# A change to a kernel

A Trainium2 kernel in raw Bass. Each change is traced through the code before it is run; then its result is given, and at the end why.

## The inputs

From the reference program:

~~~python
kernel_name = 'mk_vit_tower_d1_tok_img768_r4_67b490'
~~~

The reference program's inputs, by name, type and shape:

~~~text
x: float32 [64, 3, 128, 128]
L0_tok_conv_w: float32 [192, 3, 16, 16]
L0_tok_conv_b: float32 [192]
L0_tok_wq: float32 [192, 192]
L0_tok_bq: float32 [192]
L0_tok_wk: float32 [192, 192]
L0_tok_bk: float32 [192]
L0_tok_wv: float32 [192, 192]
L0_tok_bv: float32 [192]
L0_tok_wo: float32 [192, 192]
L0_tok_bo: float32 [192]
L0_attn_ln_gamma: float32 [192]
L0_attn_ln_beta: float32 [192]
L0_attn_uv_W: float32 [192, 896]
L0_attn_uv_b: float32 [896]
L0_attn_gamma_qk: float32 [2, 128]
L0_attn_beta_qk: float32 [2, 128]
L0_attn_w_rel: float32 [255]
L0_attn_o_W: float32 [384, 192]
L0_attn_o_b: float32 [192]
L0_ffn_Wr: float32 [8, 192]
L0_ffn_W1: float32 [8, 768, 192]
L0_ffn_b1: float32 [8, 768]
L0_ffn_W2: float32 [8, 192, 768]
L0_ffn_b2: float32 [8, 192]
L0_ffn_sW1: float32 [768, 192]
L0_ffn_sb1: float32 [768]
L0_ffn_sW2: float32 [192, 768]
L0_ffn_sb2: float32 [192]
~~~

## The kernel

This version passes the check below. Parts that the changes do not touch are left out, as marked.

~~~python
from contextlib import ExitStack
import concourse.bass as bass
from concourse import mybir
F32 = mybir.dt.float32
F32R = mybir.dt.float32r
I32 = mybir.dt.int32
U32 = mybir.dt.uint32
ALU = mybir.AluOpType
ACT = mybir.ActivationFunctionType
AX = mybir.AxisListType
P = 128
B, CH, IMG, PATCH = 64, 3, 128, 16
EMB, HEADS = 192, 12
L = (IMG // PATCH) ** 2
T = B * L
HD = EMB // HEADS
PAIRS = HEADS // 2
GT = 512
G = T // GT
SUB = GT // P
NT = T // P
KP = CH * PATCH * PATCH // P
RING = 3
HC = EMB // 2
TAIL = EMB - P
REST = 97
E_GAU, S_GAU = 384, 128
EC = E_GAU // P
NE, TOPK = 8, 2
HID = 4 * EMB
HK = HID // P
SLOT = 2 * P
SLOTS = (T * TOPK) // SLOT + NE - 1
ROW = EMB + 2
VH = HD + 1
EPS = 1e-5
# ... lines 37 to 59 stand in the diff
        eng.wait_ge(sem, n)
def apart(eng, passed):
    eng.sem_inc(passed, 1)
class Packed:
    def __init__(self, sb, name, cols):
        self.hi = sb(name + "_hi", [P, cols], F32R)
        self.lo = sb(name + "_lo", [P, cols], F32R)
        self.both = sb(name + "_both", [P, cols], F32R)
        self.rest = sb(name + "_rest", [REST, cols], F32R)
# ... lines 69 to 76 left out
def round_weights(act, w, raw, done):
    act.activation(w.hi[:], raw[0], ACT.Copy).then_inc(done, 1)
    act.activation(w.both[:], raw[1], ACT.Copy).then_inc(done, 1)
    act.activation(w.rest[:], raw[2][0:REST], ACT.Copy).then_inc(done, 1)
def rest_of_weights(dve, w, raw, rounded, done):
    dve.wait_ge(rounded, 1)
    dve.tensor_tensor(w.lo[:], raw[0], w.hi[:].bitcast(F32), ALU.subtract).then_inc(done, 1)
# ... lines 84 to 107 stand in the diff
        return scope.enter_context(nc.semaphore(name))
    w_conv_hi = sb("w_conv_hi", [P, KP, EMB], F32R)
    w_conv_lo = sb("w_conv_lo", [P, KP, EMB], F32R)
# ... lines 111 to 120 left out
    w_gau = sb("w_gau_sb", [P, EC, EMB])
    b_gau = sb("b_gau_sb", [P, EMB])
    w_route = sb("w_route_sb", [P, 2, NE])
    rope_tab = sb("rope_tab", [P, 3, 2, L])
    minus_half = sb("minus_half", [P, SUB])
    eps = sb("eps", [P, SUB])
    one = sb("one", [P, SUB])
    minus_one = sb("minus_one", [P, SUB])
# ... lines 129 to 158 left out
    gated = sb("gated", [P, EC, GT])
    h2 = sb("h2", [P, SUB, EMB])
# ... lines 161 to 168 stand in the diff
    pads_in, shared_in = sem("pads_in"), sem("shared_in")
# ... lines 170 to 180 left out
    rows_set, rows_copied = sem("rows_set"), sem("rows_copied")
# ... lines 182 to 189 left out
    rope_1_ready, rope_2_half, rope_2_ready, rope_ready = sem("rope_1_ready"), sem("rope_2_half"), sem("rope_2_ready"), sem("rope_ready")
# ... lines 191 to 198 stand in the diff
    w_conv_raw = probs[:].rearrange("p s a h k -> p (s a h k)")[:, 0:KP * EMB].rearrange("p (c n) -> p c n", n=EMB)
    patch_weights = [(w_conv_raw, d["w_conv"]), (b_conv, d["b_conv"])]
    qkv_weights = [(t, d["w_qkv"][:, i]) for i, t in enumerate(qkv_raw)]
    weights = [(t, d["w_uv"][:, i]) for i, t in enumerate(uv_raw)]
    weights += [
# ... lines 204 to 218 stand in the diff
    def cut(j):
        return slice(P, EMB) if j else slice(0, P)
# ... lines 221 to 238 left out
    def _(sp):
# ... lines 240 to 247 left out
        sp.dma_start(b_gau[:], d["b_gau"].broadcast_to([P, EMB])).then_inc(weights_in, 16)
        def load_patches(g):
            sp.wait_ge(patches_split, KP * g)
            sp.dma_start(patches, d["patches"][bass.ds(g, 1)].rearrange("a p c t -> p (a c) t")).then_inc(patches_in, 16)
        def store_h2(g):
# ... lines 253 to 283 stand in the diff
        cleared = [q_b[:], k_a[:], k_b[:], v_ones[:]]
        ones = [att_t[HC:HC + 1, :, 0, :]]
        ones += [v_ones[64 * i:64 * i + 64, :, :, i, HD::VH] for i in range(2)]
# ... lines 287 to 293 stand in the diff
            pool.memset(biased[rows], value).then_inc(rows_set, 1)
# ... lines 295 to 320 left out
        def rope_second(g):
# ... lines 322 to 326 left out
            pool.tensor_tensor(by_image(rope_2), by_image(rope_2), table(2), ALU.add).then_inc(rope_2_ready, 1)
        def coef2_of(g):
            pool.wait_ge(var2_ready, g + 1)
            least(pool, x3_ready, SUB * g)
            pool.tensor_tensor(coef2[:, 1, :], coef2[:, 0, :], minus_half[:], ALU.pow).then_inc(coef2_step, 1)
            pool.wait_ge(coef2_step, 2 * g + 1)
# ... lines 333 to 340 stand in the diff
        def front(g):
            coef1(g)
# ... lines 343 to 349 stand in the diff
    def _(act):
        def round_patches(g, chunks=(0, KP)):
# ... lines 352 to 419 left out
        def x3_t_out(g, j):
            act.wait_ge(x3_turned, 2 * g + j + 1)
            least(act, route_done, 2 * g)
            least(act, x3_t_kept, 32 * g)
            n = TAIL if j else P
# ... lines 425 to 431 stand in the diff
                               bias=coef2[:, 2, s:s + 1]).then_inc(x3_ready, 1)
        def front(g):
# ... lines 434 to 462 left out
            probs_t_out(g + 1, 0)
# ... lines 464 to 475 stand in the diff
# ... lines 476 to 518 left out
# ... lines 519 to 524 stand in the diff
# ... lines 525 to 529 left out
        act.wait_ge(const_ready, N_CONST)
# ... lines 531 to 548 left out
    def _(pe):
# ... lines 550 to 597 left out
        def turn_probs(g, s):
            pe.wait_ge(exp_done, SUB * g + s + 1)
            for a in range(PAIRS):
                out = psum[:, score_banks(s) + a // 3, P * (a % 3):P * (a % 3) + P]
                m = pe.transpose(out, probs[:, s % 2, a].rearrange("p i k -> p (i k)"), ident)
            m.then_inc(probs_turned, 1)
        def pv(g, s):
            pe.wait_ge(probs_t_act, SUB * g + s + 1)
# ... lines 606 to 611 stand in the diff
# ... lines 612 to 687 left out
        def route(g, subtiles):
            pe.wait_ge(x3_t_ready, 2 * g + 2)
            for s in subtiles:
                for j in range(2):
# ... lines 692 to 697 stand in the diff
# ... lines 698 to 733 left out
        def both(g, more):
# ... lines 735 to 738 left out
# ... lines 739 to 744 stand in the diff
# ... lines 745 to 800 left out
# ... lines 801 to 806 stand in the diff
# ... lines 807 to 838 left out
    def _(dve):
# ... lines 840 to 879 left out
        def shift(g, s):
            dve.wait_ge(scores_done, SUB * g + s + 1)
            x = psum[:, score_banks(s):score_banks(s) + 2, 0:PAIRS * L].rearrange("p i (a k) -> p i a k", k=L)
            top = row_max[:, s % 2, :, :]
# ... lines 884 to 910 left out
        def moments1_end(g, stat_base):
            dve.wait_ge(stat_step, stat_base + 4)
            apart(dve, dve_passed)
            for s in range(SUB):
                ins = dve.bn_aggr(mean_var1[:, s, :], stats1[:, s, :]).then_inc(stat_step, 1)
# ... lines 916 to 923 left out
        def silu(g, k):
            bank, cols = (6 + k % 2, 512) if k < 5 else (6 + k % 2, E_GAU)
            dve.wait_ge(tanh_ready, 9 * g + k + 1)
            if k == 1:
                least(dve, rope_2_half, g)
            if k == 5:
                least(dve, kv_done, EC * g)
            dest = base[:, k, :] if k < 2 else u_t[:, k - 2, :] if k < 5 else v_nat[:, k - 5, :]
            dve.scalar_tensor_tensor(dest, tanh[:, k % 3, 0:cols], 1.0, psum[:, bank, 0:cols], ALU.add, ALU.mult)\
               .then_inc(silu_ready, 1)
# ... lines 934 to 963 left out
        def moments2(g, stat_base):
# ... lines 965 to 969 left out
            apart(dve, dve_passed)
# ... lines 971 to 973 left out
# ... lines 974 to 980 stand in the diff
# ... lines 981 to 1007 left out
            silu(g, 4)
# ... lines 1009 to 1023 stand in the diff
            silu(b, 8)
# ... lines 1025 to 1061 left out
            silu(g, 4)
# ... lines 1063 to 1073 stand in the diff
            h2_out(g, 0)
# ... lines 1075 to 1078 left out
        dve.tensor_tensor(w_conv_lo[:], w_conv_raw, w_conv_hi[:].bitcast(F32), ALU.subtract).then_inc(w_conv_split, 1)
        split_patches(0)
        dve.wait_ge(const_ready, N_CONST)
        rest_of_weights(dve, w_qkv, qkv_raw, qkv_hi, qkv_lo)
# ... lines 1083 to 1088 stand in the diff
        shift(0, 1)
        probs_t_out(0, 0)
        probs_t_out(0, 1)
        normalise(0, 0)
# ... lines 1093 to 1106 stand in the diff
    ws2_hi = sb("ws2_hi", [P, HK, EMB], F32R)
    ws2_lo = sb("ws2_lo", [P, HK, EMB], F32R)
    h_t = sb("h_t", [P, 2, HK, SLOT])
# ... lines 1110 to 1112 left out
    h2_in, out_rows = (h_t_flat[:, 3 * HID + HS * EMB * i:3 * HID + HS * EMB * (i + 1)].rearrange("p (s e) -> p s e", e=EMB)
                       for i in range(2))
    bs2 = sb("bs2_sb", [P, EMB])
    x3_in = sb("x3_in", [P, 2, HT])
# ... lines 1117 to 1141 stand in the diff
    x3t_in, shared_in, b2_in, w2_in, h2_loaded = sem("x3t_in"), sem("shared_in"), sem("b2_in"), sem("w2_in"), sem("h2_loaded")
# ... lines 1143 to 1145 left out
    ones_ready, mask_ready, ranks_done, route_step = sem("ones_ready"), sem("mask_ready"), sem("ranks_done"), sem("route_step")
# ... lines 1147 to 1154 stand in the diff
    w1_main_in, w1_tail_in, w1_hi, w1_lo = sem("w1_main_in"), sem("w1_tail_in"), sem("w1_hi"), sem("w1_lo")
# ... lines 1156 to 1158 left out
    tokens_ready, added, pool_passed = sem("tokens_ready"), sem("added"), sem("pool_passed")
    SHARED_LOADS = 16 * 2
    HALVES = 2 * G
    RANKS = 6
# ... lines 1163 to 1185 left out
    def _(sp):
# ... lines 1187 to 1190 left out
        def load_h2(g, half):
            sp.dma_start(h2_in, d["h2"][bass.ds(g, 1), :, HS * half:HS * half + HS, :].rearrange("a p s e -> p (a s) e")).then_inc(h2_loaded, 16)
        def load_w1_main(e):
            sp.dma_start(w1_raw[0], d["w1"][bass.ds(e, 1), :, 0, :].rearrange("a p n -> p (a n)")).then_inc(w1_main_in, 16)
        def load_w1_tail(e):
# ... lines 1196 to 1202 stand in the diff
        load_h2(0, 0)
        sp.dma_start(b2[:].rearrange("p e n -> p (e n)"), d["b2"].broadcast_to([P, NE * EMB])).then_inc(b2_in, 16)
        def store(h):
            sp.wait_ge(shared_ready, HS * h + HS)
            sp.dma_start(d["out"][bass.ds(HT * h, HT), :].rearrange("(s p) e -> p s e", p=P), out_rows).then_inc(out_stored, 16)
# ... lines 1208 to 1229 left out
        def group(g, more):
            first = isinstance(g, int) and g == 0
# ... lines 1232 to 1239 stand in the diff
        with sp.Fori(0, (SLOTS - 1) // 2) as i:
# ... lines 1241 to 1245 left out
            load(2 * i + 3, 1)
# ... lines 1247 to 1283 stand in the diff
            apart(pool, pool_passed)
            pool.tensor_copy(meta[:, bass.ds(s, 1)].rearrange("p a j w -> p (a j) w"), x_slot[:, par, :, EMB:ROW]).then_inc(meta_ready, 1)
        def add_rows(s, par, half):
# ... lines 1287 to 1302 left out
    def _(act):
# ... lines 1304 to 1317 left out
        def w1_tail_hi(e):
            act.wait_ge(w1_tail_in, 32 * (e + 1))
            act.activation(expert_part(w1.rest, e), w1_raw[2][0:REST], ACT.Copy).then_inc(w1_hi, 1)
            act.activation(expert_part(w1.both, e), w1_raw[1], ACT.Copy).then_inc(w1_hi, 1)
        def group(g, more):
            hs_hi_out(2 * g, 0)
            x_hi_out(2 * g + 1)
# ... lines 1325 to 1331 stand in the diff
            if more:
# ... lines 1333 to 1339 stand in the diff
        act.activation(ws2_hi[:], ws2_raw, ACT.Copy).then_inc(shared_hi, 1)
# ... lines 1341 to 1382 left out
    def _(pe):
# ... lines 1384 to 1401 left out
        def group(g, more):
# ... lines 1403 to 1407 left out
            ys(2 * g, 0)
# ... lines 1409 to 1422 stand in the diff
        def turn_x(s, par, half):
            pe.wait_ge(x_slot_in[par], 16 * (half + 1))
# ... lines 1425 to 1449 left out
        def step(s, par, half):
            before = expert(s - 1)
# ... lines 1452 to 1458 left out
        pe.wait_ge(table_ready, 1)
        slots(pe, step)
# ... lines 1461 to 1475 stand in the diff
            dve.tensor_tensor(x3_t.lo[:], x3_in[:, 0, :], x3_t.hi[:].bitcast(F32), ALU.subtract).then_inc(x_lo, 1)
            dve.tensor_tensor(x3_t.both[TAIL:P], x3_in[0:TAIL, 1, :], x3_t.both[0:TAIL].bitcast(F32), ALU.subtract).then_inc(x_lo, 1)
# ... lines 1478 to 1503 left out
        dve.tensor_scalar(bs2[:], bs2[:], 0.1 * TOPK, None, ALU.mult).then_inc(bias_scaled, 1)
        dve.wait_ge(shared_hi, 4)
# ... lines 1506 to 1559 stand in the diff
# ... lines 1560 to 1562 left out
        def group(g, more):
# ... lines 1564 to 1573 left out
            if not more:
# ... lines 1575 to 1584 stand in the diff
        def x_lo_of_slot(s):
            dve.wait_ge(x_t_hi, 3 * s + 3)
            least(dve, h_done, HK // 2 * s)
            dve.tensor_tensor(x3_t.lo[:], psum[:, 0, 0:SLOT], x3_t.hi[:].bitcast(F32), ALU.subtract).then_inc(x_t_lo, 1)
            dve.tensor_tensor(x3_t.both[TAIL:P], psum[0:TAIL, 0, SLOT:2 * SLOT], x3_t.both[0:TAIL].bitcast(F32), ALU.subtract).then_inc(x_t_lo, 1)
# ... lines 1590 to 1623 left out
def lay_out(x):
# ... lines 1625 to 1642 left out
    patches = a["x"].reshape(G, B // G, CH, side, PATCH, side, PATCH).transpose(0, 2, 4, 6, 1, 3, 5)
    patches = patches.reshape(G, KP, P, GT).transpose(0, 2, 1, 3)
# ... lines 1645 to 1659 left out
    w_route = np.zeros((P, 2, NE), np.float32)
# ... lines 1661 to 1671 left out
    rel = a["L0_attn_w_rel"][np.where(inside, m - n + L - 1, 0)]
    rel_bias = np.where(inside, rel, np.float32(-1e30))
    head_mask = np.zeros((P, 2), np.float32)
# ... lines 1675 to 1684 stand in the diff
    w = dict(
        patches=patches, w_conv=w_conv, b_conv=columns(a["L0_tok_conv_b"]), w_qkv=w_qkv, head_mask=head_mask,
        w_o=w_o, w_uv=w_uv, ln_gamma=ln_gamma, ln_beta=ln_beta,
        qk_gain=pair_up(gq), qk_shift=pair_up(bqk), rope=rope, rel_bias=rel_bias,
        w_gau=a["L0_attn_o_W"].reshape(EC, P, EMB).transpose(1, 0, 2), b_gau=a["L0_attn_o_b"][None],
        w_route=w_route, w1=w1, w2=w2, b2=a["L0_ffn_b2"].reshape(1, -1),
        ws1=packed(a["L0_ffn_sW1"].T, a["L0_ffn_sb1"]), ws2=a["L0_ffn_sW2"].T.reshape(HK, P, EMB).transpose(1, 0, 2),
        bs2=a["L0_ffn_sb2"][None], consts=consts.astype(np.float32), pad_rows=pad_rows, token_ids=token_ids,
# ... lines 1693 to 1701 left out
~~~

## The check

Each version is built for the chip and then run in the instruction-level simulator with its race detector on. The run must end, and the outputs must be finite and agree with the reference within bounds. A version can fail by a data race, a semaphore race, a deadlock, NaN or inf, wrong values, a read of memory that it has not written, or a refusal by the build. The simulator fills memory that was never written with NaN and refuses most reads of bytes that still belong to an earlier tile.

## Change 1, to the kernel above

~~~diff
--- before.py
+++ after.py
@@ -37,23 +37,23 @@
 FAR = 3e38
 WUV = 2 * E_GAU + 2 * S_GAU
 HT, HS = GT // 2, SUB // 2
-QUARTERS = 4
-QT = NT // QUARTERS
+REGION = T
+PIECE = REGION // G
 def declare(nc):
     shapes = dict(
         patches=[G, P, KP, GT], w_conv=[P, KP, EMB], b_conv=[P, 2], w_qkv=[P, 3, 3 * EMB],
         head_mask=[P, 2], w_o=[HC + 1, 2, EMB], w_uv=[P, 3, WUV], ln_gamma=[P, 3], ln_beta=[P, 2, REST],
         qk_gain=[P, 2, 2], qk_shift=[P, 2, 2], rope=[P, 2, L], rel_bias=[P, P], w_gau=[P, EC, EMB],
         b_gau=[1, EMB], w_route=[P, 2, NE], w1=[NE, P, 3, HID], w2=[P, NE, HK, EMB], b2=[1, NE * EMB],
-        ws1=[P, 3, HID], ws2=[P, HK, EMB], bs2=[1, EMB], consts=[P, 2 * P + NE + SLOTS + 1],
+        ws1=[P, 3, HID], ws2=[P, HK, EMB], bs2=[1, EMB], consts=[P, 2 * P + 2 * NE + SLOTS + 1],
     )
     d = {k: nc.dram_tensor(k, s, F32, kind="ExternalInput").ap() for k, s in shapes.items()}
-    d["pad_rows"] = nc.dram_tensor("pad_rows", [SLOT, ROW], F32, kind="ExternalInput").ap()
+    d["pad_rows"] = nc.dram_tensor("pad_rows", [PIECE, ROW], F32, kind="ExternalInput").ap()
     d["token_ids"] = nc.dram_tensor("token_ids", [P, NT], F32, kind="ExternalInput").ap()
     d["out"] = nc.dram_tensor("out", [T + SLOT, EMB], F32, kind="ExternalOutput").ap()
     d["x3t"] = nc.dram_tensor("x3t", [G, P, 2, GT], F32, kind="Internal").ap()
     d["h2"] = nc.dram_tensor("h2_of_groups", [G, P, SUB, EMB], F32, kind="Internal").ap()
-    d["slot_rows"] = nc.dram_tensor("slot_rows", [(SLOTS + 1) * SLOT, ROW], F32, kind="Internal").ap()
+    d["slot_rows"] = nc.dram_tensor("slot_rows", [NE * REGION + SLOT, ROW], F32, kind="Internal").ap()
     return d
 def least(eng, sem, n):
     if not isinstance(n, int) or n > 0:
@@ -84,24 +84,88 @@
     dve.wait_ge(rounded, 3)
     dve.tensor_tensor(w.rest[0:TAIL], raw[2][0:TAIL], w.rest[0:TAIL].bitcast(F32), ALU.subtract).then_inc(done, 1)
     dve.tensor_tensor(w.rest[REST - 1:REST], raw[2][REST - 1:REST], w.rest[REST - 1:REST].bitcast(F32), ALU.subtract).then_inc(done, 1)
+class Routes:
+    def __init__(self, keep):
+        self.rows_of_x = None
+        self.logits = keep("logits", [P, SUB, NE])
+        self.chosen = keep("chosen", [P, TOPK, SUB, NE])
+        self.place = keep("place", [P, SUB, NE])
+        self.by_k = keep("by_k", [P, TOPK, SUB, NE])
+        self.mask = keep("mask", [P, SUB, NE])
+        self.top = keep("top", [P, TOPK, SUB])
+        self.at_expert = keep("at_expert", [P, SUB])
+        self.gap = keep("gap", [P, SUB])
+        self.gate = keep("gate", [P, 3, SUB])
+        self.before = keep("before", [P, SUB + 1, NE])
+        self.rows_f = keep("rows_f", [P, TOPK, SUB])
+        self.rows = keep("rows", [P, TOPK, SUB], U32)
+        self.token_ids = keep("token_ids_sb", [P, NT])
+class Chain:
+    def __init__(self, eng, sem, done):
+        self.eng, self.sem, self.done = eng, sem, done
+    def __call__(self, ins):
+        self.done = self.done + 1
+        ins.then_inc(self.sem, 1)
+        self.eng.wait_ge(self.sem, self.done)
+def by_token(x):
+    return x.unsqueeze(1).broadcast_to([P, SUB, NE])
+def by_expert(x):
+    return x.unsqueeze(2).broadcast_to([P, SUB, NE])
+def pick(dve, link, r, iota, k):
+    link(dve.tensor_reduce(r.top[:, k, :], r.logits[:], AX.X, ALU.max))
+    link(dve.tensor_tensor(r.place[:], r.logits[:], by_expert(r.top[:, k, :]), ALU.is_lt))
+    link(dve.scalar_tensor_tensor(r.place[:], r.place[:], float(NE), by_token(iota), ALU.mult, ALU.add))
+    link(dve.tensor_reduce(r.at_expert[:], r.place[:], AX.X, ALU.min))
+    link(dve.tensor_tensor(r.chosen[:, k], by_token(iota), by_expert(r.at_expert[:]), ALU.is_equal))
+def pick_first(dve, link, r, iota):
+    pick(dve, link, r, iota, 0)
+    link(dve.scalar_tensor_tensor(r.logits[:], r.chosen[:, 0], -FAR, r.logits[:], ALU.mult, ALU.add))
+def pick_second(dve, link, r, iota, gap_ready, mask_ready):
+    pick(dve, link, r, iota, 1)
+    dve.tensor_tensor(r.gap[:], r.top[:, 1, :], r.top[:, 0, :], ALU.subtract).then_inc(gap_ready, 1)
+    dve.tensor_tensor(r.mask[:], r.chosen[:, 0], r.chosen[:, 1], ALU.add).then_inc(mask_ready, 1)
+def place_tokens(dve, link, r, ranks, totals, ranks_read):
+    for t in range(SUB):
+        link(dve.tensor_tensor(r.before[:, t + 1, :], r.before[:, t, :], totals[:, t, :], ALU.add))
+    dve.tensor_tensor(r.place[:], ranks, r.before[:, 0:SUB, :], ALU.add).then_inc(ranks_read, 1)
+def rows_and_gates(dve, link, r, ranks_read, n_read, rows_ready, gates_ready):
+    dve.wait_ge(ranks_read, n_read)
+    link(dve.tensor_tensor(r.by_k[:], r.chosen[:], r.place[:].unsqueeze(1).broadcast_to([P, TOPK, SUB, NE]), ALU.mult))
+    link(dve.tensor_reduce(r.rows_f[:], r.by_k[:], AX.X, ALU.add))
+    dve.tensor_copy(r.rows[:], r.rows_f[:]).then_inc(rows_ready, 1)
+    link(dve.tensor_copy(r.before[:, 0, :], r.before[:, SUB, :]))
+    link(dve.tensor_scalar(r.gap[:], r.gate[:, 2, :], 1.0, None, ALU.add))
+    link(dve.reciprocal(r.gate[:, 0, :], r.gap[:]))
+    dve.tensor_tensor(r.gate[:, 1, :], r.gate[:, 2, :], r.gate[:, 0, :], ALU.mult).then_inc(gates_ready, 1)
+LINKS = 6 + 5 + 4 + 5
+def count_ranks(pe, psum, r, tri, ones, done):
+    flat = r.mask[:].rearrange("p t e -> p (t e)")
+    pe.matmul(psum[:, 0:SUB * NE], tri, flat, start=True, stop=True)
+    pe.matmul(psum[:, SUB * NE:2 * SUB * NE], ones, flat, start=True, stop=True).then_inc(done, 1)
+def send_rows(pool, d, r, sent):
+    for k in range(TOPK):
+        for t in range(SUB):
+            pool.indirect_dma_start(out=d["slot_rows"], out_offset=bass.IndirectOffsetOnAxis(ap=r.rows[:, k, t:t + 1], axis=0),
+                                    in_=r.rows_of_x[:, k, t, :], in_offset=None).then_inc(sent, 16)
 def build_program(nc, d):
     with ExitStack() as whole:
         def keep(name, shape, dt=F32):
             return whole.enter_context(nc.sbuf_tensor(name, shape, dt))
         psum = whole.enter_context(nc.psum_tensor("psum", [P, 8, 512], F32))
-        w2_flat = keep("w2_sb", [P, max(NE * HK * EMB, NT * ROW + KP * GT)])
-        w2 = w2_flat[:, 0:NE * HK * EMB].rearrange("p (e c n) -> p e c n", c=HK, n=EMB)
-        x3_all = w2_flat[:, 0:NT * ROW].rearrange("p (t w) -> p t w", w=ROW)
-        patches = w2_flat[:, NT * ROW:NT * ROW + KP * GT].rearrange("p (c t) -> p c t", t=GT)
-        ws1_raw = [w2_flat[:, NT * ROW + HID * i:NT * ROW + HID * i + HID] for i in range(3)]
-        logits_all = keep("logits_all", [P, NT, NE])
-        consts = keep("consts_sb", [P, 2 * P + NE + SLOTS + 1])
+        w2_flat = keep("w2_sb", [P, NE * HK * EMB])
+        w2 = w2_flat[:].rearrange("p (e c n) -> p e c n", c=HK, n=EMB)
+        patches = w2_flat[:, 0:KP * GT].rearrange("p (c t) -> p c t", t=GT)
+        ws1_raw = [w2_flat[:, HID * i:HID * i + HID] for i in range(3)]
+        r = Routes(keep)
+        r.rows_of_x = w2_flat[:, NE * HK * EMB - TOPK * SUB * ROW:].rearrange("p (k t w) -> p k t w", k=TOPK, w=ROW)
+        all_ones = keep("all_ones", [P, P])
+        consts = keep("consts_sb", [P, 2 * P + 2 * NE + SLOTS + 1])
         ident = consts[:, 0:P]
         with ExitStack() as scope:
-            front_and_back(nc, d, scope, psum, x3_all, patches, ws1_raw, logits_all, consts, ident)
+            front_and_back(nc, d, scope, psum, patches, ws1_raw, r, all_ones, consts, ident)
         with ExitStack() as scope:
-            experts(nc, d, scope, psum, w2, x3_all, ws1_raw, logits_all, consts, ident)
-def front_and_back(nc, d, scope, psum, x3_all, patches, ws1_raw, logits_all, consts, ident):
+            experts(nc, d, scope, psum, w2, ws1_raw, r, all_ones, consts, ident)
+def front_and_back(nc, d, scope, psum, patches, ws1_raw, r, all_ones, consts, ident):
     def sb(name, shape, dt=F32):
         return scope.enter_context(nc.sbuf_tensor(name, shape, dt))
     def sem(name):
@@ -161,8 +225,12 @@
     stats2 = sb("stats2", [P, SUB, 6])
     mean_var2 = sb("mean_var2", [P, SUB, 2])
     coef2 = sb("coef2", [P, 3, SUB])
-    x3 = sb("x3", [P, SUB, EMB])
+    x3 = r.rows_of_x[:, 0, :, 0:EMB]
     x3_t = gated[:, 0:2]
+    tri, iota = consts[:, P:2 * P], consts[:, 2 * P:2 * P + NE]
+    region_starts = consts[:, 2 * P + NE:2 * P + 2 * NE]
+    ranks = psum[:, 4, 448:448 + SUB * NE].rearrange("p (t e) -> p t e", e=NE)
+    totals = psum[:, 4, 448 + SUB * NE:512].rearrange("p (t e) -> p t e", e=NE)
     weights_in, patch_weights_in, qkv_in = sem("weights_in"), sem("patch_weights_in"), sem("qkv_in")
     patches_in = sem("patches_in")
     first_patches_in = [sem(f"first_patches_in{i}") for i in range(KP // 2)]
@@ -191,8 +259,13 @@
     biased_ready, kern_ready, gated_ready = sem("biased_ready"), sem("kern_ready"), sem("gated_ready")
     h2_ready, var2_ready, coef2_ready, x3_ready, x3_t_ready = sem("h2_ready"), sem("var2_ready"), sem("coef2_ready"), sem("x3_ready"), sem("x3_t_ready")
     logits_read, coef2_step = sem("logits_read"), sem("coef2_step")
-    dve_passed, pe_passed = sem("dve_passed"), sem("pe_passed")
-    h2_kept, x3_kept, x3_t_kept = sem("h2_kept"), sem("x3_kept"), sem("x3_t_kept")
+    dve_passed, pe_passed, pool_passed = sem("dve_passed"), sem("pe_passed"), sem("pool_passed")
+    h2_kept, x3_t_kept = sem("h2_kept"), sem("x3_t_kept")
+    gap_ready, gap_exp, mask_ready = sem("gap_ready"), sem("gap_exp"), sem("mask_ready")
+    route_step, ranks_done, ranks_read = sem("route_step"), sem("ranks_done"), sem("ranks_read")
+    rows_ready, gates_ready, x_copied, sent = sem("rows_ready"), sem("gates_ready"), sem("x_copied"), sem("sent")
+    before_set = sem("before_set")
+    SENT = 16 * TOPK * SUB
     qkv_raw = [v_nat[:].rearrange("p s e -> p (s e)")[:, 3 * EMB * i:3 * EMB * i + 3 * EMB] for i in range(2)]
     qkv_raw.append(u_t[:].rearrange("p c t -> p (c t)")[:, 0:3 * EMB])
     uv_raw = [t[:].rearrange("p q t -> p (q t)") for t in (base, rope_1, rope_2)]
@@ -204,15 +277,16 @@
         (head_mask, d["head_mask"]),
         (w_o, d["w_o"]), (gamma, d["ln_gamma"]), (beta, d["ln_beta"]),
         (qk_gain, d["qk_gain"]), (qk_shift, d["qk_shift"]), (rope, d["rope"]), (rel_bias, d["rel_bias"]),
-        (w_gau, d["w_gau"]), (w_route, d["w_route"]), (consts, d["consts"]),
+        (w_gau, d["w_gau"]), (w_route, d["w_route"]), (consts, d["consts"]), (r.token_ids, d["token_ids"]),
     ]
     N_WEIGHTS = len(weights) + 1
     ALL_WEIGHTS = 16 * N_WEIGHTS
     N_FOLDS = 13
-    N_CONST = 11
+    N_CONST = 12
     def peeled(eng, first, both, last):
         first(0)
-        with eng.Fori(1, G - 1) as g:
+        both(1, True)
+        with eng.Fori(2, G - 1) as g:
             both(g, True)
         both(G - 1, False)
         last(G - 1)
@@ -253,31 +327,36 @@
             sp.wait_ge(h2_ready, 2 * g + 2)
             sp.dma_start(d["h2"][bass.ds(g, 1)].rearrange("a p s e -> p (a s) e"), h2[:]).then_inc(h2_kept, 16)
         def store_x3(g):
-            sp.wait_ge(x3_ready, SUB * g + SUB)
-            sp.dma_start(x3_all[:, bass.ds(SUB * g, SUB), 0:EMB], x3[:]).then_inc(x3_kept, 16)
             sp.wait_ge(x3_t_ready, 2 * g + 2)
             for j, n in ((0, P), (1, TAIL)):
                 sp.dma_start(d["x3t"][bass.ds(g, 1), 0:n, j, :].rearrange("a p t -> p (a t)"), x3_t[0:n, j, :]).then_inc(x3_t_kept, 16)
+        def fill_pads(g):
+            regions = d["slot_rows"][0:NE * REGION, :].rearrange("(e p) w -> e p w", p=REGION)
+            piece = regions[:, bass.ds(PIECE * g, PIECE), :].rearrange("e (a p) w -> a e (p w)", a=16)
+            pads = d["pad_rows"].rearrange("(a p) w -> a (p w)", a=16).unsqueeze(1).broadcast_to([16, NE, PIECE // 16 * ROW])
+            sp.wait_ge(pads_in, 16 * g + 16)
+            sp.dma_start(piece, pads).then_inc(pads_in, 16)
         load_patches(1)
-        sp.dma_start(d["slot_rows"].rearrange("(s p) w -> s p w", p=SLOT),
-                     d["pad_rows"].unsqueeze(0).broadcast_to([SLOTS + 1, SLOT, ROW])).then_inc(pads_in, 16)
-        sp.dma_start(x3_all[:, :, EMB + 1:EMB + 2], d["token_ids"].unsqueeze(2),
-                     allow_slow_non_contiguous=True).then_inc(pads_in, 16)
+        sp.dma_start(d["slot_rows"][NE * REGION:, :].rearrange("(a p) w -> a (p w)", a=16),
+                     d["pad_rows"][0:SLOT, :].rearrange("(a p) w -> a (p w)", a=16)).then_inc(pads_in, 16)
+        fill_pads(0)
         load_patches(2)
         with sp.Fori(0, G - 3) as g:
             store_h2(g)
             load_patches(g + 3)
+            fill_pads(g + 1)
             store_x3(g)
+        fill_pads(G - 2)
+        fill_pads(G - 1)
         sp.wait_ge(patches_split, KP * G)
         for i, t in enumerate(ws1_raw):
             sp.dma_start(t, d["ws1"][:, i]).then_inc(shared_in, 16)
         with sp.Fori(G - 3, G) as g:
             store_h2(g)
             store_x3(g)
-        sp.wait_ge(pads_in, 32)
+        sp.wait_ge(pads_in, 16 * G + 16)
         sp.wait_ge(shared_in, 48)
         sp.wait_ge(h2_kept, 16 * G)
-        sp.wait_ge(x3_kept, 16 * G)
         sp.wait_ge(x3_t_kept, 32 * G)
     @block.gpsimd
     def _(pool):
@@ -287,7 +366,7 @@
         for n, tile in enumerate(cleared + ones):
             pool.memset(tile, 0.0 if n < len(cleared) else 1.0).then_inc(const_ready, 1)
             pool.wait_ge(const_ready, n + 1)
-        for n, (tile, value) in enumerate(((minus_half, -0.5), (eps, EPS), (one, 1.0), (minus_one, -1.0))):
+        for n, (tile, value) in enumerate(((minus_half, -0.5), (eps, EPS), (one, 1.0), (minus_one, -1.0), (all_ones, 1.0))):
             pool.memset(tile[:], value).then_inc(const_ready, 1)
             pool.wait_ge(const_ready, len(cleared + ones) + n + 1)
         for n, (rows, value) in enumerate(((slice(TAIL, REST), 0.0), (slice(TAIL, TAIL + 1), 1.0), (slice(REST - 1, REST), 1.0))):
@@ -333,8 +412,24 @@
             pool.tensor_tensor(coef2[:, 2, :], coef2[:, 1, :], mean_var2[:, :, 0], ALU.mult).then_inc(coef2_step, 1)
             pool.wait_ge(coef2_step, 2 * g + 2)
             pool.tensor_tensor(coef2[:, 2, :], coef2[:, 2, :], minus_one[:], ALU.mult).then_inc(coef2_ready, 1)
+        def dispatch(g):
+            pool.wait_ge(x3_ready, SUB * g + SUB)
+            apart(pool, pool_passed)
+            pool.tensor_copy(r.rows_of_x[:, 1, :, 0:EMB], x3).then_inc(x_copied, 1)
+            ids = r.token_ids[:, bass.ds(SUB * g, SUB)].unsqueeze(1).broadcast_to([P, TOPK, SUB])
+            pool.tensor_copy(r.rows_of_x[:, :, :, EMB + 1], ids).then_inc(x_copied, 1)
+            pool.wait_ge(rows_ready, g + 1)
+            pool.wait_ge(gates_ready, g + 1)
+            apart(pool, pool_passed)
+            pool.tensor_copy(r.rows_of_x[:, :, :, EMB], r.gate[:, 0:TOPK, :]).then_inc(x_copied, 1)
+            pool.wait_ge(x_copied, 3 * g + 3)
+            pool.wait_ge(pads_in, 16 * g + 32)
+            apart(pool, pool_passed)
+            send_rows(pool, d, r, sent)
         def both(g, more):
             add_b_gau(g - 1)
+            if not isinstance(g, int) or g > 1:
+                dispatch(g - 2)
             coef1(g)
             coef2_of(g - 1)
             rope_second(g)
@@ -343,7 +438,9 @@
             rope_second(g)
         def back(g):
             add_b_gau(g)
+            dispatch(g - 1)
             coef2_of(g)
+            pool.wait_ge(sent, SENT * (G - 1))
         pool.wait_ge(weights_in, ALL_WEIGHTS)
         peeled(pool, front, both, back)
     @block.scalar
@@ -425,7 +522,7 @@
             act.activation(x3_t[0:n, j, :], psum[0:n, 5, :], ACT.Copy).then_inc(x3_t_ready, 1)
         def x3_out(g):
             act.wait_ge(coef2_ready, g + 1)
-            least(act, x3_kept, 16 * g)
+            least(act, sent, SENT * g)
             least(act, x3_turned, 2 * g)
             for s in range(SUB):
                 act.activation(x3[:, s, :], h2[:, s, :], ACT.Identity, scale=coef2[:, 1, s:s + 1],
@@ -464,12 +561,17 @@
             tanh_of(g, 3)
             probs_t_out(g + 1, 1)
             tanh_of(g, 4)
+        def gate_exp(g):
+            act.wait_ge(gap_ready, g + 1)
+            act.activation(r.gate[:, 2, :], r.gap[:], ACT.Exp).then_inc(gap_exp, 1)
         def both(g, more):
             b = g - 1
             residual(b)
             exp(g, 2)
             att_t_out(g, 0)
             tanh_of(b, 5)
+            if not isinstance(g, int) or g > 1:
+                gate_exp(g - 2)
             h1_out(g, 0)
             if more:
                 round_patches(g + 1, (0, 2))
@@ -519,6 +621,7 @@
             tanh_of(g, 4)
         def back(g):
             residual(g)
+            gate_exp(g - 1)
             for k in range(5, 9):
                 tanh_of(g, k)
             x3_out(g)
@@ -606,6 +709,8 @@
             pe.wait_ge(probs_t_dve, SUB * g + s + 1)
             if s > 0:
                 pe.wait_ge(att_ready, 2 * (SUB * g + s))
+            if s == 2:
+                least(pe, ranks_read, g - 1)
             for a in range(PAIRS):
                 m = mm(psum[:, 4, 4 * VH * a:4 * VH * a + 4 * VH], probs_t[:, s % 2, a, :],
                        v_ones[:, s, a, :, :].rearrange("p i e -> p (i e)"), True, True)
@@ -692,6 +797,9 @@
                     k = TAIL if j else P
                     m = mm(psum[:, 5, NE * s:NE * s + NE], x3_t[0:k, j, P * s:P * s + P], w_route[0:k, j, :], j == 0, j == 1)
             m.then_inc(route_done, 1)
+        def rank(g):
+            pe.wait_ge(mask_ready, g + 1)
+            count_ranks(pe, psum[:, 4, 448:512], r, tri, all_ones[:], ranks_done)
         def front(g):
             turn_att(g, 0)
             scores(g, 3)
@@ -739,6 +847,8 @@
             proj(g, 0)
             gqk(b)
             turn_att(g, 1)
+            if not isinstance(g, int) or g > 1:
+                rank(g - 2)
             uv(b, 6)
             proj(g, 1)
             turn_probs(g, 2)
@@ -801,6 +911,7 @@
         def back(g):
             uv(g, 5)
             gqk(g)
+            rank(g - 1)
             for k in range(6, 9):
                 uv(g, k)
             for c in range(EC):
@@ -974,7 +1085,20 @@
             dve.tensor_scalar(coef2[:, 0, :], mean_var2[:, :, 1], EPS, None, ALU.add).then_inc(var2_ready, 1)
         def logits_out(g):
             dve.wait_ge(route_done, 2 * g + 2)
-            dve.tensor_copy(logits_all[:, bass.ds(SUB * g, SUB), :], psum[:, 5, 0:SUB * NE].rearrange("p (s e) -> p s e", e=NE)).then_inc(logits_read, 1)
+            dve.tensor_copy(r.logits[:], psum[:, 5, 0:SUB * NE].rearrange("p (s e) -> p s e", e=NE)).then_inc(logits_read, 1)
+        def route_first(g):
+            dve.wait_ge(logits_read, g + 1)
+            pick_first(dve, Chain(dve, route_step, LINKS * g), r, iota)
+        def route_second(g):
+            least(dve, ranks_done, g)
+            pick_second(dve, Chain(dve, route_step, LINKS * g + 6), r, iota, gap_ready, mask_ready)
+        def route_places(g):
+            dve.wait_ge(ranks_done, g + 1)
+            place_tokens(dve, Chain(dve, route_step, LINKS * g + 11), r, ranks, totals, ranks_read)
+        def route_rows(g):
+            least(dve, sent, SENT * g)
+            dve.wait_ge(gap_exp, g + 1)
+            rows_and_gates(dve, Chain(dve, route_step, LINKS * g + 15), r, ranks_read, g + 1, rows_ready, gates_ready)
         def front(g):
             normalise(g, 1)
             shift(g, 3)
@@ -1009,15 +1133,22 @@
             shift(g + 1, 2)
         def both(g, more):
             b = g - 1
+            routed = not isinstance(g, int) or g > 1
             normalise(g, 1)
             rope_out(b)
+            if routed:
+                route_second(g - 2)
             silu(b, 5)
             shift(g, 3)
             kern_out(b)
             silu(b, 6)
+            if routed:
+                route_places(g - 2)
             probs_t_out(g, 2)
             if more:
                 split_patches(g + 1, (0, 2))
+            if routed:
+                route_rows(g - 2)
             silu(b, 7)
             normalise(g, 2)
             probs_t_out(g, 3)
@@ -1063,11 +1194,16 @@
             logits_out(b)
             if more:
                 shift(g + 1, 2)
+            route_first(b)
         def back(g):
             rope_out(g)
+            route_second(g - 1)
             silu(g, 5)
             kern_out(g)
-            for k in range(6, 9):
+            route_places(g - 1)
+            silu(g, 6)
+            route_rows(g - 1)
+            for k in range(7, 9):
                 silu(g, k)
             for c in range(EC):
                 gate_out(g, c)
@@ -1083,6 +1219,8 @@
         tok_lo_out(0, 0)
         tok_lo_out(0, 1)
         dve.wait_ge(weights_in, ALL_WEIGHTS)
+        dve.tensor_copy(r.before[:, 0, :], region_starts).then_inc(before_set, 1)
+        dve.wait_ge(before_set, 1)
         rotary_tables()
         qk_out(0)
         shift(0, 0)
@@ -1093,14 +1231,15 @@
         shift(0, 2)
         peeled(dve, front, both, back)
         dve.wait_ge(logits_read, G)
-def experts(nc, d, scope, psum, w2, x3_all, ws1_raw, logits_all, consts, ident):
+def experts(nc, d, scope, psum, w2, ws1_raw, r, all_ones, consts, ident):
     def sb(name, shape, dt=F32):
         return scope.enter_context(nc.sbuf_tensor(name, shape, dt))
     def sem(name):
         return scope.enter_context(nc.semaphore(name))
     tri = consts[:, P:2 * P]
     experts_iota = consts[:, 2 * P:2 * P + NE]
-    slot_starts = consts[:, 2 * P + NE:2 * P + NE + SLOTS + 1]
+    region_starts = consts[:, 2 * P + NE:2 * P + 2 * NE]
+    slot_starts = consts[:, 2 * P + 2 * NE:2 * P + 2 * NE + SLOTS + 1]
     w1 = Packed(sb, "w1", NE * HID)
     b2 = sb("b2_sb", [P, NE, EMB])
     ws1 = Packed(sb, "ws1", HID)
@@ -1117,25 +1256,16 @@
     x3_t = Packed(sb, "x3_t", HT)
     hs_hi = sb("hs_hi", [P, HK, HT], F32R)
     hs_lo = sb("hs_lo", [P, HK, HT], F32R)
-    ones = sb("ones", [P, P])
-    routing = sb("routing", [P, 2 * TOPK, NT, NE])
-    chosen, running = routing[:, 0:TOPK], routing[:, TOPK:2 * TOPK]
-    x_slot = routing[:].rearrange("p q t e -> p (q t e)")[:, 0:4 * ROW].rearrange("p (q j w) -> p q j w", q=2, w=ROW)
-    mask = sb("mask", [P, NT, NE])
-    place = sb("place", [P, NT, NE])
-    rows_f = sb("rows_f", [P, TOPK, NT])
-    rows = sb("rows", [P, TOPK, NT], U32)
-    top = sb("top", [P, TOPK, NT])
-    at_expert = sb("at_expert", [P, NT])
-    gap = sb("gap", [P, NT])
-    gate = sb("gate", [P, 3, NT])
+    x_slot = sb("x_slot", [P, 2, 2, ROW])
     padded_i = sb("padded_i", [P, NE], I32)
     padded = sb("padded", [P, NE])
     ends = sb("ends", [P, 2, NE])
-    starts = sb("starts", [P, NE])
+    jump = sb("jump", [P, NE])
     past = sb("past", [1, SLOTS + 1, NE])
     slot_expert_f = sb("slot_expert_f", [1, SLOTS + 1])
     slot_expert = sb("slot_expert", [1, SLOTS + 1], I32)
+    slot_row_f = sb("slot_row_f", [1, SLOTS + 1])
+    slot_row = sb("slot_row", [1, SLOTS + 1], I32)
     meta = sb("meta", [P, SLOTS + 1, 2, 2])
     y_slot = sb("y_slot", [P, 2, 2, EMB])
     tokens = sb("tokens", [P, 2], U32)
@@ -1147,8 +1277,8 @@
     ranks_read = sem("ranks_read")
     gates_ready = sem("gates_ready")
     gap_ready, gap_exp, table_ready = sem("gap_ready"), sem("gap_exp"), sem("table_ready")
-    rows_ready, gate_set = sem("rows_ready"), sem("gate_set")
-    dispatched = [sem(f"dispatched{q}") for q in range(QUARTERS)]
+    rows_ready, x_copied, sent = sem("rows_ready"), sem("x_copied"), sem("sent")
+    SENT = 16 * TOPK * SUB
     meta_ready = sem("meta_ready")
     x_slot_in = [sem("x_slot_in0"), sem("x_slot_in1")]
     x_turned, x_t_hi, x_t_lo = sem("x_turned"), sem("x_t_hi"), sem("x_t_lo")
@@ -1196,7 +1326,8 @@
             for i in (1, 2):
                 sp.dma_start(w1_raw[i], d["w1"][bass.ds(e, 1), :, i, :].rearrange("a p n -> p (a n)")).then_inc(w1_tail_in, 16)
         def load(s, par):
-            sp.dma_start(x_slot[:, par], d["slot_rows"][bass.ds(SLOT * s, SLOT), :].rearrange("(j p) w -> p j w", p=P)).then_inc(x_slot_in[par], 16)
+            row = sp.value_load(slot_row[0:1, bass.ds(s, 1)], min_val=0, max_val=NE * REGION)
+            sp.dma_start(x_slot[:, par], d["slot_rows"][bass.ds(row, SLOT), :].rearrange("(j p) w -> p j w", p=P)).then_inc(x_slot_in[par], 16)
         load_x3(0, 0)
         sp.dma_start(ws2_raw, d["ws2"]).then_inc(shared_in, 16)
         sp.dma_start(bs2[:], d["bs2"].broadcast_to([P, EMB])).then_inc(shared_in, 16)
@@ -1232,8 +1363,8 @@
             half_group(g, 0, first, True)
             half_group(g, 1, first, more)
         groups(sp, group)
-        for q in range(QUARTERS):
-            sp.wait_ge(dispatched[q], 16 * TOPK * QT)
+        sp.wait_ge(sent, SENT)
+        sp.wait_ge(table_ready, 1)
         load(0, 0)
         load(1, 1)
         store(HALVES - 1)
@@ -1247,37 +1378,27 @@
         sp.wait_ge(out_stored, 16 * HALVES)
     @block.gpsimd
     def _(pool):
-        for n, (tile, value) in enumerate(((ones[:], 1.0), (x3_in[TAIL:REST, 1, :], 0.0), (x3_in[TAIL:TAIL + 1, 1, :], 1.0),
+        for n, (tile, value) in enumerate(((x3_in[TAIL:REST, 1, :], 0.0), (x3_in[TAIL:TAIL + 1, 1, :], 1.0),
                                            (x3_in[REST - 1:REST, 1, :], 1.0))):
             pool.memset(tile, value).then_inc(ones_ready, 1)
             pool.wait_ge(ones_ready, n + 1)
         def load_w2(experts):
             for e in experts:
                 pool.dma_start(w2[:, e], d["w2"][:, e]).then_inc(w2_in, 16)
-        def dispatch(k, q):
-            for t in range(QT * q, QT * q + QT):
-                pool.indirect_dma_start(out=d["slot_rows"], out_offset=bass.IndirectOffsetOnAxis(ap=rows[:, k, t:t + 1], axis=0),
-                                        in_=x3_all[:, t, :], in_offset=None).then_inc(dispatched[q], 16)
-        behind = -(-NT * ROW // (HK * EMB))
-        freed = [min(QT * q * ROW // (HK * EMB), behind) for q in range(QUARTERS)] + [behind]
+        pool.tensor_copy(r.rows_of_x[:, 1, :, 0:EMB], r.rows_of_x[:, 0, :, 0:EMB]).then_inc(x_copied, 1)
+        ids = r.token_ids[:, NT - SUB:NT].unsqueeze(1).broadcast_to([P, TOPK, SUB])
+        pool.tensor_copy(r.rows_of_x[:, :, :, EMB + 1], ids).then_inc(x_copied, 1)
+        load_w2((3, 4, 5))
+        pool.wait_ge(rows_ready, 1)
+        pool.wait_ge(gates_ready, 1)
+        pool.tensor_copy(r.rows_of_x[:, :, :, EMB], r.gate[:, 0:TOPK, :]).then_inc(x_copied, 1)
+        pool.wait_ge(x_copied, 3)
+        send_rows(pool, d, r, sent)
         pool.wait_ge(shared_hi, 3)
         pool.wait_ge(shared_lo, 3)
-        load_w2(range(behind, NE))
-        pool.wait_ge(rows_ready, 1)
-        pool.wait_ge(gates_ready, 1)
-        pool.tensor_copy(x3_all[:, :, EMB], gate[:, 0, :]).then_inc(gate_set, 1)
-        pool.wait_ge(gate_set, 1)
-        for q in range(QUARTERS + 2):
-            if q < QUARTERS:
-                dispatch(0, q)
-            if 0 <= q - 1 < QUARTERS:
-                pool.wait_ge(dispatched[q - 1], 16 * QT)
-                pool.tensor_copy(x3_all[:, QT * (q - 1):QT * q, EMB], gate[:, 1, QT * (q - 1):QT * q]).then_inc(gate_set, 1)
-                pool.wait_ge(gate_set, q + 1)
-                dispatch(1, q - 1)
-            if q >= 2:
-                pool.wait_ge(dispatched[q - 2], 16 * TOPK * QT)
-                load_w2(range(freed[q - 2], freed[q - 1]))
+        load_w2((0, 1, 2))
+        pool.wait_ge(sent, SENT)
+        load_w2((6, 7))
         pool.wait_ge(out_stored, 16 * HALVES)
         def take_meta(s, par, half):
             pool.wait_ge(x_slot_in[par], 16 * (half + 1))
@@ -1325,7 +1446,7 @@
             if isinstance(g, int) and g == 0:
                 hs_hi_out(2 * g + 1, 1)
                 act.wait_ge(gap_ready, 1)
-                act.activation(gate[:, 2, :], gap[:], ACT.Exp).then_inc(gap_exp, 1)
+                act.activation(r.gate[:, 2, :], r.gap[:], ACT.Exp).then_inc(gap_exp, 1)
             else:
                 w1_tail_hi(g - 1)
                 hs_hi_out(2 * g + 1, 1)
@@ -1333,7 +1454,7 @@
                 x_hi_out(2 * g + 2)
             w1_main_hi(g)
         round_weights(act, ws1, ws1_raw, shared_hi)
-        act.wait_ge(ones_ready, 4)
+        act.wait_ge(ones_ready, 3)
         act.activation(x3_t.rest[TAIL:REST], x3_in[TAIL:REST, 1, :], ACT.Copy).then_inc(rows_copied, 1)
         x_hi_out(0)
         act.wait_ge(shared_in, SHARED_LOADS)
@@ -1409,14 +1530,12 @@
             hs(2 * g + 1, 1)
             if first:
                 pe.wait_ge(mask_ready, 1)
-                flat = mask[:].rearrange("p t e -> p (t e)")
-                pe.matmul(psum[:, RANKS, 0:NT * NE], tri, flat, start=True, stop=True)
-                pe.matmul(psum[:, RANKS, NT * NE:2 * NT * NE], ones[:], flat, start=True, stop=True).then_inc(ranks_done, 1)
+                count_ranks(pe, psum[:, RANKS, 0:2 * SUB * NE], r, tri, all_ones[:], ranks_done)
             ys(2 * g + 1, 1)
         pe.wait_ge(shared_hi, 3)
         pe.wait_ge(shared_lo, 3)
         pe.wait_ge(rows_copied, 1)
-        pe.wait_ge(ones_ready, 4)
+        pe.wait_ge(ones_ready, 3)
         groups(pe, group)
         def expert(s):
             return pe.value_load(slot_expert[0:1, bass.ds(s, 1)], min_val=0, max_val=NE - 1)
@@ -1461,15 +1580,7 @@
         y(SLOTS - 1, 0, expert(SLOTS - 1))
     @block.vector
     def _(dve):
-        steps = [0]
-        def link(ins):
-            steps[0] += 1
-            ins.then_inc(route_step, 1)
-            dve.wait_ge(route_step, steps[0])
-        def by_token(x):
-            return x.unsqueeze(1).broadcast_to([P, NT, NE])
-        def by_expert(x):
-            return x.unsqueeze(2).broadcast_to([P, NT, NE])
+        link = Chain(dve, route_step, 0)
         def x_lo_out(h):
             dve.wait_ge(x_hi, 3 * h + 3)
             least(dve, hs_done, HK * h)
@@ -1506,54 +1617,20 @@
         dve.tensor_tensor(ws2_lo[:], ws2_raw, ws2_hi[:].bitcast(F32), ALU.subtract).then_inc(shared_lo, 1)
         hs_lo_out(0, 0)
         x_lo_out(1)
-        for k in range(TOPK):
-            link(dve.tensor_reduce(top[:, k, :], logits_all[:], AX.X, ALU.max))
-            link(dve.tensor_tensor(place[:], logits_all[:], by_expert(top[:, k, :]), ALU.is_lt))
-            link(dve.scalar_tensor_tensor(place[:], place[:], float(NE), by_token(experts_iota), ALU.mult, ALU.add))
-            link(dve.tensor_reduce(at_expert[:], place[:], AX.X, ALU.min))
-            link(dve.tensor_tensor(chosen[:, k], by_token(experts_iota), by_expert(at_expert[:]), ALU.is_equal))
-            if k == 0:
-                link(dve.scalar_tensor_tensor(logits_all[:], chosen[:, 0], -FAR, logits_all[:], ALU.mult, ALU.add))
-        dve.tensor_tensor(gap[:], top[:, 1, :], top[:, 0, :], ALU.subtract).then_inc(gap_ready, 1)
-        dve.tensor_tensor(mask[:], chosen[:, 0], chosen[:, 1], ALU.add).then_inc(mask_ready, 1)
+        pick_second(dve, link, r, experts_iota, gap_ready, mask_ready)
         hs_lo_out(1, 1)
         dve.wait_ge(ranks_done, 1)
-        ranks = psum[:, RANKS, 0:NT * NE].rearrange("p (t e) -> p t e", e=NE)
-        totals = psum[:, RANKS, NT * NE:2 * NT * NE].rearrange("p (t e) -> p t e", e=NE)
-        link(dve.tensor_copy(running[:, 0], totals))
-        dve.tensor_tensor(place[:], ranks, running[:, 0], ALU.subtract).then_inc(ranks_read, 1)
+        place_tokens(dve, link, r, psum[:, RANKS, 0:SUB * NE].rearrange("p (t e) -> p t e", e=NE),
+                     psum[:, RANKS, SUB * NE:2 * SUB * NE].rearrange("p (t e) -> p t e", e=NE), ranks_read)
         dve.wait_ge(bias_scaled, 1)
         ys_out(0, 0)
         x_lo_out(2)
         dve.wait_ge(gap_exp, 1)
-        link(dve.tensor_scalar(gap[:], gate[:, 2, :], 1.0, None, ALU.add))
-        link(dve.reciprocal(gate[:, 0, :], gap[:]))
-        dve.tensor_tensor(gate[:, 1, :], gate[:, 2, :], gate[:, 0, :], ALU.mult).then_inc(gates_ready, 1)
-        at = 0
-        for hop in (1, 2, 4, 8, 16):
-            link(dve.tensor_tensor(running[:, 1 - at, hop:], running[:, at, hop:], running[:, at, :NT - hop], ALU.add))
-            link(dve.tensor_copy(running[:, 1 - at, :hop], running[:, at, :hop]))
-            at = 1 - at
+        rows_and_gates(dve, link, r, ranks_read, 1, rows_ready, gates_ready)
         ys_out(1, 1)
         w1_main_lo(0)
         hs_lo_out(2, 0)
         x_lo_out(3)
-        link(dve.tensor_scalar(padded_i[:], running[:, at, NT - 1, :], float(SLOT - 1), None, ALU.add))
-        link(dve.tensor_single_scalar(padded_i[:], padded_i[:], -SLOT, ALU.bitwise_and))
-        link(dve.tensor_copy(padded[:], padded_i[:]))
-        link(dve.tensor_copy(ends[:, 0], padded[:]))
-        last = 0
-        for hop in (1, 2, 4):
-            link(dve.tensor_tensor(ends[:, 1 - last, hop:], ends[:, last, hop:], ends[:, last, :NE - hop], ALU.add))
-            link(dve.tensor_copy(ends[:, 1 - last, :hop], ends[:, last, :hop]))
-            last = 1 - last
-        link(dve.tensor_tensor(starts[:], ends[:, last], padded[:], ALU.subtract))
-        link(dve.tensor_tensor(place[:], place[:], running[:, at], ALU.add))
-        link(dve.tensor_tensor(place[:], place[:], by_token(starts[:]), ALU.add))
-        for k in range(TOPK):
-            link(dve.tensor_tensor(running[:, 1 - at], chosen[:, k], place[:], ALU.mult))
-            link(dve.tensor_reduce(rows_f[:, k, :], running[:, 1 - at], AX.X, ALU.add))
-        dve.tensor_copy(rows[:], rows_f[:]).then_inc(rows_ready, 1)
         hs_lo_out(3, 1)
         ys_out(2, 0)
         x_lo_out(4)
@@ -1575,10 +1652,26 @@
                 w1_tail_lo(g)
             ys_out(2 * g + 1, 1)
         def slot_experts():
-            link(dve.tensor_tensor(past[:], slot_starts[0:1].unsqueeze(2).broadcast_to([1, SLOTS + 1, NE]),
-                                   ends[0:1, last].unsqueeze(1).broadcast_to([1, SLOTS + 1, NE]), ALU.is_ge))
+            one = slice(0, 1)
+            link(dve.tensor_tensor(padded[one], r.before[one, 0, :], region_starts[one], ALU.subtract))
+            link(dve.tensor_scalar(padded_i[one], padded[one], float(SLOT - 1), None, ALU.add))
+            link(dve.tensor_single_scalar(padded_i[one], padded_i[one], -SLOT, ALU.bitwise_and))
+            link(dve.tensor_copy(padded[one], padded_i[one]))
+            link(dve.tensor_copy(ends[one, 0], padded[one]))
+            last = 0
+            for hop in (1, 2, 4):
+                link(dve.tensor_tensor(ends[one, 1 - last, hop:], ends[one, last, hop:], ends[one, last, :NE - hop], ALU.add))
+                link(dve.tensor_copy(ends[one, 1 - last, :hop], ends[one, last, :hop]))
+                last = 1 - last
+            link(dve.tensor_scalar(jump[one], padded[one], -1.0, float(REGION), ALU.mult, ALU.add))
+            link(dve.tensor_tensor(past[:], slot_starts[one].unsqueeze(2).broadcast_to([1, SLOTS + 1, NE]),
+                                   ends[one, last].unsqueeze(1).broadcast_to([1, SLOTS + 1, NE]), ALU.is_ge))
             link(dve.tensor_reduce(slot_expert_f[:], past[:], AX.X, ALU.add))
-            dve.tensor_scalar(slot_expert[:], slot_expert_f[:], float(NE - 1), None, ALU.min).then_inc(table_ready, 1)
+            link(dve.tensor_scalar(slot_expert[:], slot_expert_f[:], float(NE - 1), None, ALU.min))
+            link(dve.tensor_tensor(past[:], past[:], jump[one].unsqueeze(1).broadcast_to([1, SLOTS + 1, NE]), ALU.mult))
+            link(dve.tensor_reduce(slot_row_f[:], past[:], AX.X, ALU.add))
+            link(dve.tensor_tensor(slot_row_f[:], slot_row_f[:], slot_starts[one], ALU.add))
+            dve.tensor_scalar(slot_row[:], slot_row_f[:], float(NE * REGION), None, ALU.min).then_inc(table_ready, 1)
         with dve.Fori(2, G - 1) as g:
             group(g, True)
         group(G - 1, False)
@@ -1675,10 +1768,11 @@
     for h in range(2):
         head_mask[(np.arange(P) // HD) % 2 == h, h] = HD ** -0.5
     consts = np.concatenate([
-        np.eye(P), np.triu(np.ones((P, P)), 1), np.tile(np.arange(NE), (P, 1)), np.tile(SLOT * np.arange(SLOTS + 1), (P, 1)),
+        np.eye(P), np.triu(np.ones((P, P)), 1), np.tile(np.arange(NE), (P, 1)), np.tile(REGION * np.arange(NE), (P, 1)),
+        np.tile(SLOT * np.arange(SLOTS + 1), (P, 1)),
     ], 1)
-    pad_rows = np.zeros((SLOT, ROW), np.float32)
-    pad_rows[:, EMB + 1] = T + np.arange(SLOT)
+    pad_rows = np.zeros((PIECE, ROW), np.float32)
+    pad_rows[:, EMB + 1] = T + np.arange(PIECE) % SLOT
     token_ids = (np.arange(NT)[None, :] * P + np.arange(P)[:, None]).astype(np.float32)
     w1 = np.stack([packed(a["L0_ffn_W1"][e].T, a["L0_ffn_b1"][e]) for e in range(NE)])
     w2 = a["L0_ffn_W2"].transpose(0, 2, 1).reshape(NE, HK, P, EMB).transpose(2, 0, 1, 3)
~~~

### Trace

1. Hunks in the diff's order.
- Constants: QUARTERS/QT go; REGION = T = 4096 and PIECE = 512 arrive. `pad_rows` is [512, 194], `slot_rows` is [33024, 194], and `consts` gains NE columns.
- Helpers: `Routes`, `Chain`, `pick_first`, `pick_second`, `place_tokens`, `rows_and_gates`, `count_ranks`, `send_rows`. `w2_flat` gets the rows buffer in its tail; `all_ones` is new.
- Front: `x3` becomes a view of `rows_of_x`; ranks and totals sit in PSUM bank 4, columns 448:512; many semaphores are new.
- `peeled` peels g=1. SP gets `fill_pads`, and `store_x3` loses one DMA. Pool gets `dispatch`, ACT `gate_exp`, PE `rank` and a wait in `pv`, DVE four `route_*` functions.
- Experts: the whole-T routing is removed, one group is routed there, `load` uses `slot_row`, the `w2` loads are reordered, `ones_ready` falls from 4 to 3, and `slot_experts` is rewritten.
- Host: `consts` and `pad_rows`.

2. Space and overlap in `w2_flat`. NE*HK*EMB = 8*6*192 = 9216 columns. `rows_of_x` takes 2*4*194 = 1552, so it starts at 7664. `patches` ends at 3072 and `ws1_raw` at 2304, so both are clear. Expert blocks are 1152 wide: 3,4,5 cover 3456..6912 (free); 0,1,2 wait for `shared_hi` and `shared_lo`; 6,7 cover 6912..9216 and wait for `sent` at SENT = 16*2*4 = 128. Closed.

3. Do pads and rows collide in DRAM? The tail DMA gives `pads_in` 16. `fill_pads(0)` waits 16 and brings 32. The loop fills pieces 1..5, then 6 and 7 follow, giving 144 = 16*8+16, the final wait. `dispatch(g)` waits 16g+32, so pieces 0..g have landed; its rows in each region are below 512(g+1), while later pieces start there. The Trainium skill's DMA page says that the full increment of 16 means all data landed. Closed by `pool.wait_ge(pads_in, 16 * g + 32)`.

4. Is `rows_of_x` rewritten under a send? `x3_out(g)` has `least(act, sent, SENT * g)`, and Pool's copies in `dispatch(g)` wait for `x3_ready` at 4g+4. `rows` and `gate` are rewritten in `route_rows(g)` after `sent` SENT*g. The three copies are awaited by `x_copied` 3g+3. Closed.

5. Deadlock across engines, at g=3. Pool waits in `dispatch(1)` for `rows_ready` 2. DVE's `route_rows(1)` needs `gap_exp` 2, from ACT's `gate_exp(1)`, which needs `gap_ready` 2 from `route_second(1)`, early in DVE `both(3)`. `route_places(1)` needs `ranks_done` 2; PE's `rank(1)` stands after `turn_att(3, 1)` and needs `mask_ready` 2 from the same early DVE code. `sent` for `route_rows(1)` is 128, produced by `dispatch(0)` in Pool `both(2)`. No cycle appears in the printed order; bodies such as `turn_att` are left out.

6. Bank 4. `pv` writes columns 0:408 and ranks use 448:512, disjoint bytes in one bank. The PE write against the DVE rank read is guarded by `if s == 2: least(pe, ranks_read, g - 1)`: at g=3 it wants 2, given by `route_places(1)`. The `pv` and rank matmuls there use start and stop true, so cleared written-bits lose no sum of theirs. Closed as far as the printed lines go.

7. Slot table. `jump` = 4096 - padded. A slot of expert e gets slot_start + 4096e - ends[e-1], its region's row. Past all ends the sum is at least 32768 and is clipped to 32768; reading 256 rows ends at 33024, the tensor's end. Closed.

8. Who runs each stage for each group? `route_first(b)` is called in `both(g)`, with b = g-1. `both` runs for g = 1, then 2..6, then 7, so b covers 0..6. `route_second`, `route_places` and `route_rows` run in `both` for g-2 = 0..5 and in `back(7)` for 6. Group 7 is left for the experts part.

9. Does anything do the first pick for group 7? The new `back` adds `route_second(g - 1)`, `route_places(g - 1)`, `route_rows(g - 1)` and no `route_first(g)`. The lines after `h2_out(g, 0)` are unprinted but unchanged: the hunk at 1063 leaves an offset of 136, and the next one is -1083 +1219, again 136. After `peeled(dve, front, both, back)` only `dve.wait_ge(logits_read, G)` stands. In the experts part the old loop over both k is replaced by `pick_second(dve, link, r, ...)` alone; the offset before it is 111 on both sides of the unprinted lines, so nothing is inserted there. `pick_first` has no other caller.

10. Consequence for tokens 3584..4095. `r.logits` holds group 7's raw logits, with no -FAR subtracted. `pick(…, 1)` therefore finds each token's best expert and stores it as chosen[:, 1]. `chosen[:, 0]` and `top[:, 0]` still hold group 6's values, left by `route_first(6)`. The token goes to an unrelated expert with gate 1/(1+exp(gap)), gap being its own maximum minus another token's maximum. The true second expert is generally missed. All memory read was written, so the numbers stay finite.

11. Side effect: where stale and fresh experts coincide, `mask` is 2 and both k have the same row, so two indirect DMAs write one DRAM row with no wait between them. Those rows differ in the gate column. Whether the detector reports this depends on how it treats scattered writes from one queue. The wrong routing does not depend on it.

12. Weighing: the pad fills, buffer reuse, bank 4 and slot table close. The missing first pick for the last group is certain on every schedule and corrupts 512 of 4096 tokens. A data race on duplicated rows is the second possibility. The forecast is wrong values.

Verdict before the run: it gives wrong values (chance of passing: 6 in 100).

### Result

The version failed with a data race.

~~~text
RaceCondition: Single-core race (core 0)
WRITE(slot_rows) without proper synchronization with prior op WRITE(slot_rows) that updates sent to 16, but this WRITE only waited on sent >= 0. Both are SDMA packets (numbered per (queue, engine) ring, over the whole run, in the order their producers registered them): prior is packet #59 on SWDGE queue 0 (qPoolDynamic) engine 0; current is packet #63 on SWDGE queue 0 (qPoolDynamic) engine 0: same ring (engine 0), but no packet from #59 up to (not including) #63 carries DMB or WB, and a bit on the later packet itself orders nothing before it. Remedy: DMB or WB on the earlier packet (or one bet [cut]
Prior Instruction I-4079 :  PL DMACopy out=[dt.float32@slot_rows_set:[[194, 33024], [1, 194]]] in=[dt.float32@w2_sb_set+7664:[[9216, 128], [1, 194]], dt.uint32@rows_set:[[8, 128], [1, 1]], R[Pool_last_index_4077]] queue=qPoolDynamic mode=Copy oob_is_err=True cce_op=AluOpType.bypass single_packet=False ant_dge_precooked=False  update:S[sent]+=16
Current Instruction I-4091 :  PL DMACopy out=[dt.float32@slot_rows_set:[[194, 33024], [1, 194]]] in=[dt.float32@w2_sb_set+8440:[[9216, 128], [1, 194]], dt.uint32@rows_set+4:[[8, 128], [1, 1]], R[Pool_last_index_4089]] queue=qPoolDynamic mode=Copy oob_is_err=True cce_op=AluOpType.bypass single_packet=False ant_dge_precooked=False  update:S[sent]+=16
~~~

## Why change 1 failed

Another version passed the same check. Against the failing version:

~~~diff
--- before.py
+++ after.py
@@ -1617,6 +1617,7 @@
         dve.tensor_tensor(ws2_lo[:], ws2_raw, ws2_hi[:].bitcast(F32), ALU.subtract).then_inc(shared_lo, 1)
         hs_lo_out(0, 0)
         x_lo_out(1)
+        pick_first(dve, link, r, experts_iota)
         pick_second(dve, link, r, experts_iota, gap_ready, mask_ready)
         hs_lo_out(1, 1)
         dve.wait_ge(ranks_done, 1)
~~~

The fault is in the expert phase, on the last token group. The changed code calls `route_first(b)` only inside `both`, so `pick_first` runs for groups 0 to 6. The expert phase then starts with `pick_second` alone. For group 7, `pick_second` puts each token's best expert in `chosen[:, 1]`, while `chosen[:, 0]` still holds group 6's choice for the same partition and subtile.

Where the two agree, `rows_and_gates` multiplies both by the same `place` and gives one row for k = 0 and k = 1. `send_rows` issues its eight indirect DMAs with no wait between them, so two unordered writes hit one `slot_rows` row.

The message fits. Source offsets 7664 and 8440 differ by 776 = 4*194, and the `rows` offsets are 0 and 4, which is k = 0 against k = 1 at t = 0. Seven groups of eight sends plus three `w2` loads make 59 packets, so #59 and #63 are these two if numbering starts at 0.

The added `pick_first` makes the two experts distinct, hence the rows distinct. That cures the cause. The deciding rule, in the message and the Trainium skill's DMA page, is that sharing a ring does not order two DMAs' writes. A chip would be harmed as well: group 7 is misrouted whichever write lands (not run).

The trace in hindsight. Steps 8 to 10 found the real cause. Step 11 even named the duplicate rows, but step 12 ranked them second and forecast wrong values. The unchecked assumption was that the collision was only a possibility that turned on "how it treats scattered writes from one queue".

Two things on the page argued against that. In `send_rows`, no wait stands between the k = 0 and k = 1 loops, and the DMA page says that two DMAs through one engine are not ordered. Also, two picks that are unrelated over eight experts would agree for roughly one token in eight. With 512 tokens, a shared row is likely to the point of near certainty. The detector works during the run, while values are compared after it, so the race is met first.

The recounts in steps 2, 3, 7 and 9 hold. Step 11's second fault does not stand in the passing version, where `pick_first` subtracts FAR from the logits of the first choice and so keeps the two choices apart.

To carry over. When a pipelined routing stage loses its call for the last group, follow the stale indices into the scattered DMAs. If two sends with no wait or explicit drain between them name one row in the run, expect the race detector to stop the run before values are compared.
